# A change to a kernel

A Trainium2 kernel in raw Bass. Each change is traced through the code before it is run; then its result is given, and at the end why.

## The inputs

From the reference program:

~~~python
kernel_name = 'mk_adj_resnorm_d4_adj_r2_64a9f6'
~~~

The reference program's inputs, by name, type and shape:

~~~text
x: float32 [64, 128, 128]
adj: int32 [64, 128, 128]
nodemask: float32 [64, 128]
L0_gnn_W_fwd: float32 [128, 128]
L0_gnn_W_bwd: float32 [128, 128]
L0_gnn_W_loop: float32 [128, 128]
L0_gnn_Wg_fwd: float32 [128, 128]
L0_gnn_Wg_bwd: float32 [128, 128]
L0_gnn_Wg_loop: float32 [128, 128]
L0_gnn_b_fwd: float32 [39, 128]
L0_gnn_b_bwd: float32 [39, 128]
L0_gnn_b_loop: float32 [1, 128]
L0_gnn_bg_fwd: float32 [39, 128]
L0_gnn_bg_bwd: float32 [39, 128]
L0_gnn_bg_loop: float32 [1, 128]
L1_gnn_W: float32 [128, 128]
L1_gnn_a_1: float32 [128, 1]
L1_gnn_a_2: float32 [128, 1]
L1_gnn_a_12: float32 [128, 128]
L1_gnn_W_1: float32 [128, 128]
L1_gnn_W_2: float32 [128, 128]
L2_gnn_Wq: float32 [128, 128]
L2_gnn_bq: float32 [128]
L2_gnn_Wk: float32 [128, 128]
L2_gnn_bk: float32 [128]
L2_gnn_Wv: float32 [128, 128]
L2_gnn_bv: float32 [128]
L2_gnn_Wo: float32 [128, 128]
L2_gnn_bo: float32 [128]
L3_gnn_W: float32 [128, 128]
L3_gnn_a: float32 [32]
~~~

## The kernel

This version passes the check below. Parts that the changes do not touch are left out, as marked.

~~~python
from contextlib import ExitStack
import concourse.bass as bass
from concourse import mybir
F32 = mybir.dt.float32
BF16 = mybir.dt.bfloat16
I32 = mybir.dt.int32
ALU = mybir.AluOpType
ACT = mybir.ActivationFunctionType
AX = mybir.AxisListType
GRAPHS, N, D = 64, 128, 128
LAYERS = 4
G = 4
BATCHES = GRAPHS // G
W = G * D
HEADS = 8
HD = D // HEADS
HP = 32
HQ = 4
ALPHA = 0.2
EPS = 1e-5
MASKED = -1e30
LOWEST = -3e38
REL_LAST = 40
RELS = REL_LAST - 1
def need(eng, sem, value):
    if not isinstance(value, int) or value > 0:
        eng.wait_ge(sem, value)
def need_or(eng, sem, value, before, count):
    if isinstance(value, int) and value <= 0:
        eng.wait_ge(before, count)
    else:
        eng.wait_ge(sem, value)
SELECTOR_STEPS = (5, 7, 8, 9, 11, 12, 13, 17)
POOL_SET = 17
LEFT, ENTERED = (2, 4), 5
AHEAD, BEHIND = 4, 14
LAP, EARLY = 6, 2
def graph(t):
    return 0 <= t < GRAPHS
def real(b):
    return not isinstance(b, int) or 0 <= b < BATCHES
def every_batch(eng, body, before=False, after=0):
    for b in range(-1 if before else 0, BATCHES + after):
        body(b, b % 2, b // 2)
def later_layers(layer1, enter, layer2, layer3):
    for t in range(BATCHES + 1):
        layer1(t)
    enter()
    for t in range(1, ENTERED):
        layer2(t)
        if t in LEFT:
            layer1(BATCHES + 2 + LEFT.index(t))
    two_layers(layer2, layer3)
def two_layers(layer2, layer3):
    for t in range(ENTERED, GRAPHS):
        layer2(t)
    for t in range(GRAPHS + BEHIND):
        layer2(GRAPHS + t)
        layer3(t)
def build(nc, t, out):
    ctx = ExitStack()
    with ctx:
        def sb(name, shape, dt=F32):
            return ctx.enter_context(nc.sbuf_tensor(name, shape, dt))
        sems = {}
        def sem(name):
            if name not in sems:
                sems[name] = ctx.enter_context(nc.semaphore(name))
            return sems[name]
        def loaded(what, b):
            return (sem(f"{what}_loaded{b}"), 16) if b < BATCHES // 2 else (sem(f"loaded{b}"), 32)
        quad = ctx.enter_context(nc.psum_tensor("quad", [128, 2048], F32))
        pair = [quad[:, i * 1024:i * 1024 + 1024] for i in range(2)]
        pair += [ctx.enter_context(nc.psum_tensor(f"pair{i}", [128, 1024], F32))[:] for i in range(2, 4)]
        bank = [pair[i // 2][:, i % 2 * 512:i % 2 * 512 + 512] for i in range(8)]
        def cols(i, n=D):
            return slice(i * n, i * n + n)
# ... lines 78 to 84 left out
        NAT = ["L0_gnn_W_loop", "L0_gnn_Wg_loop", "L1_gnn_W", "L1_gnn_a_12", "L2_gnn_Wq", "L2_gnn_Wk",
# ... lines 86 to 110 left out
        bil = sb("bil", [128, 128])
        wa1 = sb("wa1", [128, 128])
        gT = {k: sb(f"gT_{k}", [128, 128]) for k in ("loop", "fwd", "bwd")}
        qT_w = sb("qT_w", [128, 128])
        kT_w = sb("kT_w", [128, 128])
        vT_w = sb("vT_w", [128, 128])
        oT_w = sb("oT_w", [128, 128])
        a3_prod = sb("a3_prod", [128, 2 * D])
        a3_sum = sb("a3_sum", [128, 2 * HEADS])
        wh_w = sb("wh_w", [128, D + 2 * HEADS])
        X = sb("X", [128, GRAPHS * D])
        mask1 = sb("mask1", [128, GRAPHS * N], BF16)
        mask2 = sb("mask2", [128, GRAPHS * N], BF16)
        top = sb("top", [128, BATCHES])
        topmost = sb("topmost", [128, 1])
        toprow = sb("toprow", [1, 1])
        flag = sb("flag", [1, 1], I32)
        gx = sb("gx", [128, D])[:]
        xg = sb("xg", [128, D])
        xT = [sb(f"xT{s}", [128, W]) for s in range(2)]
        yb = [sb(f"yb{s}", [128, W]) for s in range(4)]
        bn = [sb(f"bn{s}", [128, G * 6]) for s in range(2)]
        mv = [sb(f"mv{s}", [128, G * 3]) for s in range(2)]
        ln = [sb(f"ln{s}", [128, 2 * G]) for s in range(2)]
        loopm = [sb(f"loopm{s}", [128, W]) for s in range(2)]
        hg = [sb(f"hg{s}", [128, 2 * W]) for s in range(2)]
        vals = [sb(f"vals{s}", [128, W]) for s in range(2)]
        work = [sb(f"work{s}", [128, 2 * W]) for s in range(2)]
        uT = [hg[s][:, 0:W] for s in range(2)]
        y2 = [hg[s][:, W:2 * W] for s in range(2)]
        small_t = vals
        lk = [work[s][:, 0:W] for s in range(2)]
        e1 = loopm
        pT1 = [work[s][:, W:2 * W] for s in range(2)]
        elu = [sb(f"elu{s}", [128, W]) for s in range(2)]
        xw1 = [sb(f"xw1{s}", [128, W]) for s in range(2)]
        z1 = [sb(f"z1{s}", [128, W]) for s in range(2)]
        nm1 = [sb(f"nm1{s}", [128, G]) for s in range(2)]
        den1 = [sb(f"den1{s}", [128, G]) for s in range(2)]
        rd1 = [sb(f"rd1{s}", [128, G]) for s in range(2)]
        y2x = [sb(f"y2x{s}", [128, G * (D + 1)]) for s in range(2)]
        qT = [uT[s] for s in range(2)]
        arena = sb("arena", [128, 16 * W])
        adj = arena[:].bitcast(I32)
        P2 = [arena[:, cols(i, 2 * W)] for i in range(3)]
# ... lines 156 to 168 left out
        def v3(ap, a):
            return ap.rearrange("p (a c) -> p a c", a=a)
        def x_of(b):
            return X[:, bass.ts(b, W)]
        def adj_of(b):
            return adj[:, bass.ts(b, W)]
        def heads_of(mask, b, g):
            return mask[:, bass.ts(G * b + g, N)].unsqueeze(1).broadcast_to([128, HQ, N])
        def terms_of(b):
            return mask1[:, bass.ts(b % 2, (G - 1) * HEADS * N)]
        def graphs_of(b):
            return terms_of(b).rearrange("p (h g c) -> p g h c", h=HEADS, g=G - 1)
        def y_of(L, b):
            return yb[(b + 2) % 4 if L == 3 else b % 2]
        def z_of(g, n):
            return bank[6 + g // 2][:, g % 2 * (D + 1):g % 2 * (D + 1) + n]
        def first_k(b):
            return bank[1] if b < 0 else bank[7]
        def first_q(b):
            return bank[2] if b < 0 else bank[7]
        def rows_of(t):
            return RING3[t % 5]
        def attend_bank(g):
            return bank[7] if g < GRAPHS - 7 else bank[6]
        def turned(g):
            return pair[0] if g in (GRAPHS - 4, GRAPHS - 2) else pair[2]
        def pv_bank(g):
            return bank[6] if g < GRAPHS - 1 else bank[4]
        def proj(t):
            return bank[0] if t < 0 else bank[5] if t == 0 else bank[6]
        def out_bank(b):
            return bank[5] if b == BATCHES - 2 else bank[6]
        prep = []
        def add(dst, lhsT, rhs=None, after=-1):
            prep.append((dst, lhsT, rhs, after))
            return len(prep) - 1
# ... lines 205 to 227 left out
        def prep_bank(i):
            return bank[(1, 2, 6, 7)[i % 4]]
        def prep_copies(eng, copy, steps):
            for i in steps:
                dst = prep[i][0]
                eng.wait_ge(sem("prep_mm"), i + 1)
                copy(dst, prep_bank(i)[:, 0:dst.shape[-1]]).then_inc(sem("prep"), 1)
        def prep_pe(pe, steps):
            for i in steps:
                dst, lhsT, rhs, after = prep[i]
                need(pe, sem("prep"), max(after + 1, i - 3))
                o = prep_bank(i)[:, 0:dst.shape[-1]]
                if rhs is None:
                    last = nc.tensor.transpose(o, lhsT, identf[:])
                else:
                    last = nc.tensor.matmul(o, lhsT, rhs, start=True, stop=True)
                last.then_inc(sem("prep_mm"), 1)
            pe.wait_ge(sem("prep"), steps[-1] + 1)
# ... lines 246 to 251 left out
        rel = sb("rel", [128, 1])
        gmv, gbn, gln = mv[0][:, 0:2], bn[0][:, 0:6], vals[0][:, 2 * D:2 * D + 3]
        STEPS = GRAPHS * (RELS + 1)
        def read_flag(eng):
            eng.wait_ge(sem("flag_set"), 1)
            return eng.value_load(flag[0:1, 0:1], min_val=0, max_val=1)
        def if_general(eng, value, body):
            with eng.If(value > 0):
                eng.wait_ge(sem("L0_norm_done"), BATCHES)
                body(eng)
                eng.wait_ge(sem("G_again"), 16 * BATCHES)
        def general_steps(eng, step, bias=None):
            step(0, 0, True, 0)
            with eng.Fori(1, GRAPHS) as g:
                step(g, g, True, 0)
            with eng.Fori(0, RELS) as r:
                if bias:
                    bias(r)
                with eng.Fori(0, GRAPHS) as g:
                    step(GRAPHS * (r + 1) + g, g, False, r)
        def general_sync(sp, value):
            def body(sp):
                def bias(r):
                    sp.wait_ge(sem("G_hg"), GRAPHS * (r + 1))
                    for i, n in enumerate(("b_fwd", "bg_fwd", "b_bwd", "bg_bwd")):
                        src = t[f"L0_gnn_{n}"][bass.ds(r, 1), :].rearrange("a d -> (a d)").partition_broadcast(128)
                        sp.dma_start(gbias[:, cols(i)], src).then_inc(sem("G_bias"), 16)
                def load(i, g, loop, r):
                    need(sp, sem("G_sum"), i)
                    sp.dma_start(gx, t["x"][bass.ds(g, 1)].rearrange("g n d -> (g n) d")).then_inc(sem("G_x"), 16)
                    sp.dma_start(ga, t["adj"][bass.ds(g, 1)].rearrange("g n d -> (g n) d")).then_inc(sem("G_adj"), 16)
                general_steps(sp, load, bias)
                def again(g):
                    sp.wait_ge(sem("G_sum"), STEPS)
                    need(sp, sem("G_y"), g)
                    sp.dma_start(gx, t["x"][bass.ds(g, 1)].rearrange("g n d -> (g n) d")).then_inc(sem("G_x"), 16)
                    sp.wait_ge(sem("G_norm"), g + 1)
                    sp.dma_start(X[:, bass.ts(g, D)], xg[:]).then_inc(sem("G_kept"), 16)
# ... lines 290 to 296 left out
        def find_flag(dve):
            dve.wait_ge(sem("top_mm"), 1)
            nc.vector.tensor_reduce(toprow[:], bank[0][0:1, 0:128], AX.X, ALU.max).then_inc(sem("top_set"), 1)
            dve.wait_ge(sem("top_set"), 2)
            nc.vector.tensor_scalar(flag[:], toprow[:], 1.0, None, ALU.is_ge).then_inc(sem("flag_set"), 1)
# ... lines 302 to 306 left out
                def bias(r):
                    dve.wait_ge(sem("G_onehot"), GRAPHS * (r + 1))
                    dve.wait_ge(sem("G_bias"), 64 * (r + 1))
                    nc.vector.tensor_scalar(rel[:], rel[:], 1.0, None, ALU.add).then_inc(sem("G_rel"), 1)
# ... lines 311 to 353 left out
        def masks_of_heads(dve):
            dve.wait_ge(sem("params"), sems["n_params"])
            dve.wait_ge(sem("pool_ready"), 1)
            nc.vector.tensor_reduce(evenodd[:], headmask[:].rearrange("p (a b) -> p b a", b=2), AX.X, ALU.add)\
              .then_inc(sem("kmask_set"), 1)
            dve.wait_ge(sem("kmask_set"), 1)
            nc.vector.tensor_scalar(bk2[:], evenodd[:], qk_bias[:, 1:2], None, ALU.mult).then_inc(sem("kmask_set"), 1)
# ... lines 361 to 373 left out
        def general_act(act, value):
            def body(act):
                prep_copies(act, nc.scalar.copy, range(usual, len(prep)))
                def step(i, g, loop, r):
                    act.wait_ge(sem("G_hg"), i + 1)
                    gate = v3(ghg, 4)[:, 1:(2 if loop else 4):2, :]
                    nc.scalar.activation(gate, gate, ACT.Sigmoid).then_inc(sem("G_gate"), 1)
                general_steps(act, step)
            if_general(act, value, body)
# ... lines 383 to 406 left out
            def body(pool):
                def norm(g):
                    need(pool, sem("G_kept"), 16 * g)
                    pool.wait_ge(sem("G_stats"), g + 1)
                    nc.gpsimd.tensor_tensor(gln[:, 2:3], gln[:, 1:2], neghalf[:, 0:1], ALU.pow)
                    pool.drain()
                    nc.gpsimd.tensor_scalar(xg[:], yb[0][:, 0:D], gln[:, 0:1], gln[:, 2:3], ALU.add, ALU.mult)\
                      .then_inc(sem("G_norm"), 1)
                norm(0)
                with pool.Fori(1, GRAPHS) as g:
                    norm(g)
            if_general(pool, value, body)
        @block.sync
        def _(sp):
            for b in range(BATCHES):
                sp.dma_start(v3(x_of(b), G), t["x"][bass.ts(b, G)].rearrange("g n d -> n g d"))\
                  .then_inc(loaded("x", b)[0], 16)
                sp.dma_start(v3(adj_of(b), G), t["adj"][bass.ts(b, G)].rearrange("g n m -> n g m"))\
                  .then_inc(loaded("adj", b)[0], 16)
            general_sync(sp, read_flag(sp))
            sp.wait_ge(sem("pool_set"), POOL_SET)
            sp.wait_ge(sem("L1_logits_mm"), BATCHES)
            for i in range(2 * (G - 1)):
                sp.dma_start(graphs_of(i // (G - 1))[:, i % (G - 1)], v3(sel1[:], HEADS)).then_inc(sem("L3_terms"), 16)
            sp.wait_ge(sem("L3_terms"), 32 * (G - 1))
            def terms(b):
                sp.wait_ge(sem("L3_eT"), b + 1)
                need(sp, sem("L3_s_mm"), G * (b - 1))
                for part in range(3):
                    row = 32 * part + 2 * HEADS
                    sp.dma_start(terms_of(b)[row:row + 1, :].rearrange("p (h c) -> p h c", h=HEADS),
                                 eT[b % 2][32 * part:32 * part + HEADS, D:]).then_inc(sem("L3_terms"), 16)
            for b in range(4):
                terms(b)
            for b in range(BATCHES):
                if real(b + 4):
                    terms(b + 4)
                if b < BATCHES - 1:
                    sp.wait_ge(sem("L3_norm_done"), b + 1)
                    sp.dma_start(out[bass.ts(b, G)].rearrange("g n d -> n g d"), v3(x_of(b), G)).then_inc(sem("stored"), 16)
            sp.wait_ge(sem("last_norm"), 1)
            sp.dma_start(out[GRAPHS - G:GRAPHS - 1].rearrange("g n d -> n g d"), v3(x_of(BATCHES - 1)[:, 0:3 * D], G - 1))              .then_inc(sem("stored"), 16)
            sp.wait_ge(sem("last_norm"), 2)
            sp.dma_start(out[GRAPHS - 1], x_of(BATCHES - 1)[:, cols(G - 1)]).then_inc(sem("stored"), 16)
            sp.wait_ge(sem("stored"), 16 * (BATCHES + 1))
        def norm_pow(pool, L, b, s, turn):
            pool.wait_ge(sem(f"L{L}_stats_done"), b + 1)
            nc.gpsimd.tensor_tensor(ln[s][:, G:2 * G], ln[s][:, G:2 * G], neghalf[:], ALU.pow)\
              .then_inc(sem("rstd"), 1)
            pool.wait_ge(sem("rstd"), BATCHES * L + b + 1)
        def norm_scale(L, b, s, graphs):
            for g in graphs:
                last = nc.gpsimd.tensor_scalar(x_of(b)[:, cols(g)], y_of(L, b)[:, cols(g)], ln[s][:, g:g + 1],
                                               ln[s][:, G + g:G + g + 1], ALU.add, ALU.mult)
            if g == G - 1:
                last.then_inc(sem(f"L{L}_norm_done"), 1)
        def norm_pool(pool, L, b, s, turn):
            norm_pow(pool, L, b, s, turn)
            norm_scale(L, b, s, range(G))
        def y_slot_free(dve, L, b):
            if L == 3:
                if b in (2, 3):
                    dve.wait_ge(sem("L2_norm_done"), BATCHES - 3 + b)
                need(dve, sem("L3_norm_done"), b - 3)
            elif b < 2:
                if L > 0:
                    dve.wait_ge(sem(f"L{L - 1}_norm_done"), BATCHES - 1 + b)
            else:
                dve.wait_ge(sem(f"L{L}_norm_done"), b - 1)
        def stats_nodes(dve, L, b, s, graphs):
            dve.wait_ge(sem(f"L{L}_y_done"), b + 1)
            for g in graphs:
                nc.vector.bn_stats(bn[s][:, cols(g, 6)], y_of(L, b)[:, cols(g)])
        def stats_done(dve, L, s):
            dve.drain()
            for g in range(G):
                nc.vector.bn_aggr(mv[s][:, 3 * g:3 * g + 2], bn[s][:, cols(g, 6)])
            dve.drain()
            m = v3(mv[s][:], G)
            nc.vector.tensor_reduce(ln[s][:, 0:G], m[:, :, 0:1], AX.X, ALU.add, negate=True)
            nc.vector.tensor_reduce(ln[s][:, G:2 * G], m[:, :, 1:3], AX.X, ALU.add).then_inc(sem(f"L{L}_stats_done"), 1)
        def stats_dve(dve, L, b, s):
            stats_nodes(dve, L, b, s, range(G))
            stats_done(dve, L, s)
        @block.gpsimd
        def _(pool):
# ... lines 493 to 497 left out
            def select(out_, pattern, base, op=ALU.not_equal, fill=1.0, step=1):
                nonlocal steps
                nc.gpsimd.affine_select(out=out_, in_=out_, compare_op=op, fill=fill, base=base,
                                        pattern=pattern, channel_multiplier=step).then_inc(sem("pool_set"), 1)
                steps += 1
                pool.wait_ge(sem("pool_set"), steps)
# ... lines 504 to 523 left out
            def layer0(b, s, turn):
                if b == BATCHES - 1:
                    value.append(read_flag(pool))
                norm_pool(pool, 0, b, s, turn)
# ... lines 528 to 530 left out
            def layer1(t):
# ... lines 532 to 544 left out
                if real(b):
                    norm_scale(1, b, b % 2, range(G))
            def residual(b):
                pool.wait_ge(sem("L1_elu"), b + 1)
                nc.gpsimd.tensor_tensor(yb[b % 2][:], elu[b % 2][:], x_of(b), ALU.add)\
                  .then_inc(sem("L1_y_done"), 1)
            def enter():
                norm_pool(pool, 1, BATCHES - 3, (BATCHES - 3) % 2, 0)
                layer2(0)
                residual(BATCHES - 2)
            def selectors(k):
# ... lines 556 to 563 left out
                elif k % 2:
                    select(v3(sel2[:], HEADS), [[-1, HEADS], [0, 128]], -32 * (k // 2 - 1))
                else:
                    select(v3(sel1[:], HEADS), [[-1, HEADS], [0, 128]], -32 * (k // 2 - 1) - HEADS)
            def layer2(t):
                if t in SELECTOR_STEPS:
                    selectors(SELECTOR_STEPS.index(t))
                if graph(t):
                    pool.wait_ge(sem("L2_max"), t + 1)
                    nc.gpsimd.tensor_tensor(v3(P2[t % 3], HEADS), v3(P2[t % 3], HEADS),
                                            nmx2[t % 2][:].unsqueeze(2).broadcast_to([128, HEADS, N]), ALU.add)\
                      .then_inc(sem("L2_less_max"), 1)
                b, j = t // G, t % G
                if j == 2 and real(b):
                    if b == 0:
                        pool.wait_ge(sem("bo_set"), 1)
                    pool.wait_ge(sem("L2_xT_mm"), b + 1)
                    x = v3(x_of(b), G)
                    nc.gpsimd.tensor_tensor(x, x, bo2[:].unsqueeze(1).broadcast_to([128, G, D]), ALU.add)\
                      .then_inc(sem("L2_x_bo"), 1)
                b, j = t // G - 3, t % G
                if j == 3 and real(b):
                    norm_pow(pool, 2, b, b % 2, b // 2)
                    norm_scale(2, b, b % 2, (0, 1))
                if j == 0 and real(b - 1):
                    norm_scale(2, b - 1, (b - 1) % 2, (2, 3))
            def last_graphs(k, end):
                b, s = BATCHES - 1, (BATCHES - 1) % 2
                rstd = ln[s][:, G:2 * G]
                pool.wait_ge(sem("last_stats"), end)
                nc.gpsimd.tensor_tensor(rstd[:, k:end], rstd[:, k:end], neghalf[:, k:end], ALU.pow).then_inc(sem("rstd"), 1)
                pool.wait_ge(sem("rstd"), LAYERS * BATCHES - 1 + (2 if k else 1))
                for i in range(k, end):
                    last = nc.gpsimd.tensor_scalar(x_of(b)[:, cols(i)], y_of(3, b)[:, cols(i)], ln[s][:, i:i + 1],
                                                   rstd[:, i:i + 1], ALU.add, ALU.mult)
                last.then_inc(sem("last_norm"), 1)
            def layer3(t):
                if graph(t - 1):
                    pool.wait_ge(sem("L3_max"), t)
                    p = rows_of(t - 1)
                    nc.gpsimd.tensor_tensor(v3(p, HEADS), v3(p, HEADS),
                                            nmx2[(t - 1) % 2][:].unsqueeze(2).broadcast_to([128, HEADS, N]), ALU.subtract)\
                      .then_inc(sem("L3_less_max"), 1)
                b, j = t // G, t % G
                if j == 0 and real(b - 2) and b - 2 < BATCHES - 1:
                    pool.wait_ge(sem("L3_on"), G * (b - 1))
                    y = y_of(3, b - 2)
                    nc.gpsimd.tensor_tensor(y[:], y[:], x_of(b - 2), ALU.add).then_inc(sem("L3_y_done"), 1)
                if j == 3 and real(b - 2) and b - 2 < BATCHES - 1:
                    norm_pow(pool, 3, b - 2, b % 2, b // 2)
                    if t != GRAPHS - 1:
                        norm_scale(3, b - 2, b % 2, (0, 1))
                if j == 0 and real(b - 3) and b - 3 < BATCHES - 1:
                    norm_scale(3, b - 3, (b - 3) % 2, range(G) if t == GRAPHS else (2, 3))
                if t == GRAPHS + 5:
                    last_graphs(0, G - 1)
                if t == GRAPHS + 6:
                    last_graphs(G - 1, G)
            later_layers(layer1, enter, layer2, layer3)
        @block.scalar
        def _(act):
            def row(ap, n):
                return ap.rearrange("a n -> (a n)").partition_broadcast(128) if len(ap.shape) == 2 else ap.partition_broadcast(128)
            def col(ap):
                return ap.rearrange("n a -> n a") if len(ap.shape) == 2 else ap.unsqueeze(1)
            act.dma_start(nat["L0_gnn_W_loop"], t["L0_gnn_W_loop"][:, :]).then_inc(sem("L0_params"), 16)
            act.dma_start(nat["L0_gnn_Wg_loop"], t["L0_gnn_Wg_loop"][:, :]).then_inc(sem("L0_params"), 16)
            act.wait_ge(sem("pool_set"), 1)
            for part in range(3):
                at = slice(32 * part, 32 * part + 1)
                for half, n in enumerate(("b_loop", "bg_loop")):
                    act.dma_start(bias_rest[at, cols(half)], t[f"L0_gnn_{n}"][:, :]).then_inc(sem("bias_loaded"), 16)
            nc.scalar.activation(act_warm[:], minus_one[:], ACT.Sigmoid)
            loads = [(nat[n], t[n][:, :]) for n in NAT[2:]]
            loads += [(a_cols[:, 0:1], col(t["L1_gnn_a_1"])), (a_cols[:, 1:2], col(t["L1_gnn_a_2"])),
# ... lines 639 to 671 left out
            def exponential(b):
                act.wait_ge(sem("L1_less_max"), b + 1)
                need(act, sem("L1_pT_mm"), b - 1)
                nc.scalar.activation(e1[b % 2][:], lk[b % 2], ACT.Exp).then_inc(sem("L1_exp"), 1)
            def negative(b):
                act.wait_ge(sem("L1_z"), b + 1)
                need(act, sem("L1_y_done"), b - 1)
                nc.scalar.activation(elu[b % 2][:], z1[b % 2][:], ACT.Relu, bias=minus_one[:], scale=-1.0).then_inc(sem("L1_neg"), 1)
            def negative_exp(b):
                act.wait_ge(sem("L1_neg"), b + 1)
                nc.scalar.activation(elu[b % 2][:], elu[b % 2][:], ACT.Exp, scale=-1.0).then_inc(sem("L1_elu_exp"), 1)
            def transposed_out(b):
                act.wait_ge(sem("L1_pT_mm"), b + 1)
                need(act, sem("L1_z_mm"), b - 1)
                nc.scalar.copy(pT1[b % 2], bank[4]).then_inc(sem("L1_pT"), 1)
            def queries_in(b):
                act.wait_ge(sem("L2_xT_mm"), b + 1)
                if b == 0:
                    act.wait_ge(sem("L1_xw_mm"), BATCHES - 1)
                elif b == 1:
                    act.wait_ge(sem("L1_xw_mm"), BATCHES)
                else:
                    act.wait_ge(sem("L2_v_mm"), b - 1)
                nc.scalar.copy(xT[b % 2][:], proj(G * (b - 1))).then_inc(sem("L2_xT"), 1)
            def keys_out(b):
                act.wait_ge(sem("L2_k_mm"), b + 1)
                need(act, sem("L2_s_mm"), G * (b - 1))
                if b == 0:
                    act.wait_ge(sem("kmask_set"), 2)
                    act.wait_ge(sem("mask2_made"), BATCHES)
                k = kk[b % 2].rearrange("p (g e n) -> p e g n", g=G, e=2)
                for e in range(2):
                    last = nc.scalar.activation(k[:, e], v3(first_k(b - 1), G), ACT.Identity, bias=bk2[:, e:e + 1],
                                                scale=evenodd[:, e:e + 1])
                last.then_inc(sem("L2_k"), 1)
            def queries_out(b):
                act.wait_ge(sem("L2_q_mm"), b + 1)
                need(act, sem("L2_s_mm"), G * (b - 1))
                nc.scalar.activation(qT[b % 2], first_q(b - 1), ACT.Identity, bias=qk_bias[:, 2:3],
                                     scale=HD ** -0.5).then_inc(sem("L2_q"), 1)
            def enter():
                exponential(BATCHES - 1)
                keys_out(0)
                queries_out(0)
                transposed_out(BATCHES - 1)
                negative(BATCHES - 2)
                negative_exp(BATCHES - 2)
                layer2(0)
# ... lines 720 to 762 left out
            def slope(t):
                if graph(t):
                    act.wait_ge(sem("L3_s_mm"), t + 1)
                    need(act, sem("L3_max"), t - 1)
                    nc.scalar.activation(t3[t % 2], pair[t % 2], ACT.Relu, scale=ALPHA - 1.0).then_inc(sem("L3_scaled"), 1)
            def layer2(t):
# ... lines 769 to 792 left out
                if j == 3 and real(b + 1):
                    queries_out(b + 1)
                if graph(t - 3):
                    act.wait_ge(sem("L2_pv_mm"), t - 2)
                    need(act, sem("L2_out_mm"), t - 4)
                    nc.scalar.copy(oT[(t - 3) % 2][:], pv_bank(t - 3)[:, 0:2 * N]).then_inc(sem("L2_oT"), 1)
                if graph(t - 1):
                    act.wait_ge(sem("L2_less_max"), t)
                    p = P2[(t - 1) % 3]
                    nc.scalar.activation(p, p, ACT.Exp).then_inc(sem("L2_exp"), 1)
                if graph(t - 2):
                    act.wait_ge(sem("L2_pT_mm"), t - 1)
                    need(act, sem("L2_pv_mm"), t - 3)
                    nc.scalar.copy(pT2[t % 2], pair[2]).then_inc(sem("L2_pT"), 1)
            def values_out(b):
                act.wait_ge(sem("L3_v_mm"), b + 1)
                need(act, sem("L3_pv_mm"), G * (b - 1))
                nc.scalar.copy(vx[b % 2][:].rearrange("p (a c) -> p a c", c=HP)[:, :, 0:HD],
                               v3(bank[6], G * HEADS)).then_inc(sem("L3_v"), 1)
            def heads_out(g):
                act.wait_ge(sem("L3_pv_mm"), g + 1)
                need(act, sem("L3_out_mm"), g - 1)
                nc.scalar.copy(oT[g % 2][:], attend_bank(g)[:, 0:2 * N]).then_inc(sem("L3_oT"), 1)
            def exp_of(t):
                if graph(t):
                    act.wait_ge(sem("L3_less_max"), t + 1)
                    p = rows_of(t)
                    nc.scalar.activation(p, p, ACT.Exp).then_inc(sem("L3_exp"), 1)
            def layer3(t):
                g = t - 5
                if graph(g):
                    act.wait_ge(sem("L3_pT_mm"), g + 1)
                    need(act, sem("L3_pv_mm"), g - 1)
                    nc.scalar.copy(pT2[g % 2], turned(g)).then_inc(sem("L3_pT"), 1)
                if t >= GRAPHS:
                    exp_of(t - 3)
                b, k = (t + AHEAD - 1) // G, (t + AHEAD - 1) % G
                if real(b) and b > 0:
                    if k == 0 and b > 1:
                        act.wait_ge(sem("L3_xT_mm"), b + 1)
                        need(act, sem("L3_v_mm"), b - 1)
                        nc.scalar.copy(xT[b % 2][:], bank[6]).then_inc(sem("L3_xT"), 1)
                if t == 4:
                    values_out(1)
                if t >= EARLY:
                    slope(t)
                if graph(g):
                    heads_out(g)
                if t < GRAPHS:
                    exp_of(t - 3)
            later_layers(layer1, enter, layer2, layer3)
        def split_e(dve, b, o):
            e = v3(o[:, 0:G * 2 * HEADS], G)
            dve.wait_ge(sem("L3_e_mm"), b + 1)
            need(dve, sem("L3_eT_mm"), b)
            for part in range(3):
                at = v3(ep[:], G)[:, :, 32 * part:32 * part + 2 * HEADS]
                need(dve, sem("L3_split"), 5 * b + 2 * part)
                nc.vector.tensor_copy(at, e).then_inc(sem("L3_split"), 1)
                if part < 2:
                    dve.wait_ge(sem("L3_split"), 5 * b + 2 * part + 1)
                    nc.vector.tensor_tensor(e, e, at, ALU.subtract).then_inc(sem("L3_split"), 1)
        @block.vector
        def _(dve):
            for s in range(2):
                nc.vector.memset(v3(mv[s][:], G)[:, :, 2:3], EPS)
            nc.vector.memset(bias3[:], 0.0).then_inc(sem("dve_set"), 1)
            for s in range(2):
                nc.vector.memset(vx[s][:], 0.0).then_inc(sem("dve_set"), 1)
            dve.wait_ge(sem("dve_set"), 3)
            for s in range(2):
                nc.vector.memset(vx[s][:].rearrange("p (a c) -> p a c", c=HP)[:, :, HD:HD + 1], 1.0)
            dve.wait_ge(sem("dve_set"), 1)
            dve.wait_ge(sem("bias_loaded"), 96)
            for part in range(3):
                row = slice(32 * part, 32 * part + 1)
                nc.vector.tensor_copy(bias_part[:], bias_rest[:]).then_inc(sem("bias_split"), 1)
                dve.wait_ge(sem("bias_split"), 2 * part + 1)
                last = nc.vector.tensor_copy(v3(bias3[row, :], 2), bias_part[row, :].unsqueeze(1).broadcast_to([1, 2, 2 * D]))
                if part < 2:
                    last = nc.vector.tensor_tensor(bias_rest[:], bias_rest[:], bias_part[:], ALU.subtract)
                last.then_inc(sem("bias_split"), 1)
                if part < 2:
                    dve.wait_ge(sem("bias_split"), 2 * part + 2)
            def layer0(b, s, turn):
                if real(b):
# ... lines 879 to 890 left out
                if real(b - 1):
                    dve.wait_ge(sem("L0_z_mm"), b)
                    y_slot_free(dve, 0, b - 1)
                    nc.vector.scalar_tensor_tensor(yb[1 - s][:], bank[3], 0.0, x_of(b - 1), ALU.max, ALU.add)\
                      .then_inc(sem("L0_y_done"), 1)
                    if b == BATCHES - 1:
# ... lines 897 to 928 left out
            def elu_sum(b):
                s = b % 2
                dve.wait_ge(sem("L1_elu_exp"), b + 1)
                nc.vector.scalar_tensor_tensor(elu[s][:], z1[s][:], -1.0, elu[s][:], ALU.max, ALU.add)\
                  .then_inc(sem("L1_elu"), 1)
            def normalised(b):
                s = b % 2
                dve.wait_ge(sem("L1_z_mm"), b + 1)
                nc.vector.reciprocal(rd1[s][:].rearrange("p (i g) -> p i g", i=2), v3(pair[3], 2)[:, :, D:2 * D + 2:D + 1])\
                  .then_inc(sem("L1_rden"), 1)
                dve.wait_ge(sem("L1_rden"), b + 1)
                for g in range(G):
                    last = nc.vector.scalar_tensor_tensor(z1[s][:, cols(g)], z_of(g, D), rd1[s][:, g:g + 1],
                                                          xw1[s][:, cols(g)], ALU.mult, ALU.add)
                last.then_inc(sem("L1_z"), 1)
            def enter():
                stats_dve(dve, 1, BATCHES - 3, (BATCHES - 3) % 2)
                layer2(0)
                elu_sum(BATCHES - 2)
                normalised(BATCHES - 1)
            def terms_out(b):
                dve.wait_ge(sem("L3_eT_mm"), b + 1)
                need(dve, sem("L3_s_mm"), G * (b - 1))
                nc.vector.tensor_copy(eT[b % 2][:], bank[6].bitcast(BF16)[:, 0:W]).then_inc(sem("L3_eT"), 1)
            def leaky_max(t):
                if graph(t):
                    p = rows_of(t)
                    if 2 <= t <= 4:
# ... lines 957 to 966 left out
            def layer2(t):
# ... lines 968 to 972 left out
                if t == GRAPHS + 3:
                    terms_out(1)
                if graph(t):
                    p = P2[t % 3].rearrange("p (s e n) -> p s e n", s=4, e=2)
                    s = quad[:].rearrange("p (s e n) -> p s e n", s=4, e=4)[:, :, 0:2]
# ... lines 978 to 983 left out
                if j == 2 and real(b - 3):
                    stats_done(dve, 2, (b - 3) % 2)
                if graph(t):
                    dve.wait_ge(sem("L2_masked"), t + 1)
                    need(dve, sem("L2_less_max"), t - 1)
                    nc.vector.tensor_reduce(nmx2[t % 2][:], v3(P2[t % 3], HEADS), AX.X, ALU.max, negate=True)\
                      .then_inc(sem("L2_max"), 1)
                g = t - 4
                if graph(g):
                    o = bank[7][:, 0:2 * N].rearrange("p (h c) -> p h c", h=HEADS)
                    dve.wait_ge(sem("L2_out_mm"), g + 1)
                    nc.vector.reciprocal(rd3[g % 2][:], o[:, :, HD]).then_inc(sem("L2_rden"), 1)
                    if g % G == 0:
                        need(dve, sem("L2_onT_mm"), g // G - 1)
                    dve.wait_ge(sem("L2_rden"), g + 1)
                    nc.vector.tensor_tensor(v3(on[g // G % 2][:, cols(g % G)], HEADS), o[:, :, 0:HD],
                                            rd3[g % 2][:].unsqueeze(2).broadcast_to([128, HEADS, HD]), ALU.mult)\
                      .then_inc(sem("L2_on"), 1)
                if j < 2 and real(b - 3):
                    stats_nodes(dve, 2, b - 3, (b - 3) % 2, (2 * j, 2 * j + 1))
                last = b - 2 == BATCHES - 1
                if j == (0 if last else 2) and real(b - 2):
                    dve.wait_ge(sem("L2_onT_mm"), b - 1)
                    need(dve, sem("L2_o_mm"), b - 2)
                    nc.vector.tensor_copy(onT, out_bank(b - 2)).then_inc(sem("L2_onT"), 1)
                if j == (1 if last else 3) and real(b - 2):
                    dve.wait_ge(sem("L2_o_mm"), b - 1)
                    dve.wait_ge(sem("L2_x_bo"), b - 1)
                    y_slot_free(dve, 2, b - 2)
                    nc.vector.tensor_tensor(yb[b % 2][:], out_bank(b - 2), x_of(b - 2), ALU.add).then_inc(sem("L2_y_done"), 1)
            def last_graphs(k):
                b, s = BATCHES - 1, (BATCHES - 1) % 2
                y, m = y_of(3, b)[:, cols(k)], mv[s][:, 3 * k:3 * k + 3]
                if k == 0:
                    dve.wait_ge(sem("L3_norm_done"), BATCHES - 2)
                dve.wait_ge(sem("L3_on"), GRAPHS - G + k + 1)
                nc.vector.tensor_tensor(y, y, x_of(b)[:, cols(k)], ALU.add).then_inc(sem("last_y"), 1)
                dve.wait_ge(sem("last_y"), k + 1)
                nc.vector.bn_stats(bn[s][:, cols(k, 6)], y)
                dve.drain()
                nc.vector.bn_aggr(m[:, 0:2], bn[s][:, cols(k, 6)])
                dve.drain()
                nc.vector.tensor_reduce(ln[s][:, k:k + 1], m[:, 0:1], AX.X, ALU.add, negate=True)
                nc.vector.tensor_reduce(ln[s][:, G + k:G + k + 1], m[:, 1:3], AX.X, ALU.add).then_inc(sem("last_stats"), 1)
            def layer3(t):
                g = t - 6
                o = bank[7][:, 2 * N:4 * N].rearrange("p (h c) -> p h c", h=HEADS)
                if graph(g):
                    if g % G == 0:
                        y_slot_free(dve, 3, g // G)
                    dve.wait_ge(sem("L3_out_mm"), g + 1)
                    nc.vector.reciprocal(rd3[g % 2][:], o[:, :, HD]).then_inc(sem("L3_rden"), 1)
                    dve.wait_ge(sem("L3_rden"), g + 1)
                    nc.vector.tensor_tensor(v3(y_of(3, g // G)[:, cols(g % G)], HEADS), o[:, :, 0:HD],
                                            rd3[g % 2][:].unsqueeze(2).broadcast_to([128, HEADS, HD]), ALU.mult)\
                      .then_inc(sem("L3_on"), 1)
                b, k = (t + AHEAD - 1) // G, (t + AHEAD - 1) % G
                if k == 2 and real(b) and b > 1:
                    terms_out(b)
                b, j = t // G, t % G
                if t > EARLY:
                    leaky_max(t - 1)
                b, k = (t + AHEAD - 1) // G, (t + AHEAD - 1) % G
                if k == 3 and real(b) and b > 1:
                    dve.wait_ge(sem("L3_v_mm"), b + 1)
                    need(dve, sem("L3_pv_mm"), G * (b - 1))
                    nc.vector.tensor_copy(vx[b % 2][:].rearrange("p (a c) -> p a c", c=HP)[:, :, 0:HD],
                                          v3(bank[6], G * HEADS)).then_inc(sem("L3_v"), 1)
                if k == 1 and real(b) and b > 1:
                    split_e(dve, b, bank[6])
                b = t // G
                if j == 3 and real(b - 2) and b - 2 < BATCHES - 1:
                    stats_done(dve, 3, b % 2)
                if graph(g) and g >= GRAPHS - G:
                    last_graphs(g - GRAPHS + G)
                if j in (1, 2) and real(b - 2) and b - 2 < BATCHES - 1:
                    stats_nodes(dve, 3, b - 2, b % 2, (2 * j - 2, 2 * j - 1))
            later_layers(layer1, enter, layer2, layer3)
        @block.tensor
        def _(pe):
            mm = nc.tensor.matmul
            pe.wait_ge(sem("ident"), 1)
            pe.wait_ge(sem("L0_params"), 32)
            prep_pe(pe, range(first))
            def transposes(dst, src, n):
                for i in range(n):
                    last = nc.tensor.transpose(dst[:, cols(i)], src[:, cols(i)], identf[:])
                return last
            def layer0(b, s, turn):
                if real(b + 1):
                    pe.wait_ge(*loaded("x", b + 1))
                    need(pe, sem("L0_xT"), b + 1)
                    transposes(bank[0], x_of(b + 1), G).then_inc(sem("L0_xT_mm"), 1)
                if real(b):
                    pe.wait_ge(sem("L0_xT"), b + 1)
# ... lines 1079 to 1103 left out
            def layer1(t):
# ... lines 1105 to 1112 left out
                if real(t):
                    pe.wait_ge(sem("L0_norm_done"), t + 1)
                    need(pe, sem("L1_xT"), t)
                    transposes(bank[0], x_of(t), G).then_inc(sem("L1_xT_mm"), 1)
                if t == BATCHES:
                    pe.wait_ge(sem("L1_norm_done"), 1)
                    pe.wait_ge(sem("L1_xT"), BATCHES)
                    transposes(proj(-G), x_of(0), G).then_inc(sem("L2_xT_mm"), 1)
                if real(b):
                    pe.wait_ge(sem("L1_uT"), b + 1)
# ... lines 1123 to 1142 left out
            def turn_p(b):
                pe.wait_ge(sem("L1_exp"), b + 1)
                need(pe, sem("L1_pT"), b)
                transposes(bank[4], e1[b % 2], G).then_inc(sem("L1_pT_mm"), 1)
            def aggregate(b):
                pe.wait_ge(sem("L1_pT"), b + 1)
                pe.wait_ge(sem("L1_xw"), b + 1)
                need(pe, sem("L1_z"), b)
                for g in range(G):
                    last = mm(z_of(g, D + 1), pT1[b % 2][:, cols(g)], y2x[b % 2][:, cols(g, D + 1)], start=True, stop=True)
                last.then_inc(sem("L1_z_mm"), 1)
            def enter():
                turn_p(BATCHES - 1)
                pe.wait_ge(sem("L1_xw"), BATCHES)
                layer2(0)
                aggregate(BATCHES - 1)
            def scores(t):
                b, j = t // G, t % G
                if not graph(t):
                    return
                if j == 0:
# ... lines 1164 to 1182 left out
            def logit_terms(b, o):
                for i in range(G):
                    last = mm(o[:, cols(i, 2 * HEADS)], xT[b % 2][:, cols(i)], wh_w[:, D:], start=True, stop=True)
                last.then_inc(sem("L3_e_mm"), 1)
            def terms_back(b, o):
                pe.wait_ge(sem("L3_split"), 5 * (b + 1))
                for i in range(G):
                    last = nc.tensor.transpose(o.bitcast(BF16)[:, cols(i)], ep[:, cols(i)], identb[:])
                last.then_inc(sem("L3_eT_mm"), 1)
            def values(b, o):
                for i in range(G):
                    last = mm(o[:, cols(i)], xT[b % 2][:, cols(i)], wh_w[:, 0:D], start=True, stop=True)
                last.then_inc(sem("L3_v_mm"), 1)
            def back(b):
                if b < BATCHES - 2:
                    need(pe, sem("L2_oT"), G * (b + 2))
                elif b == BATCHES - 2:
                    pe.wait_ge(sem("L2_pT"), GRAPHS)
                else:
                    pe.wait_ge(sem("L3_v"), 2)
                pe.wait_ge(sem("L2_on"), G * (b + 1))
                transposes(out_bank(b), on[b % 2], G).then_inc(sem("L2_onT_mm"), 1)
            def project_out(b):
                pe.wait_ge(sem("L2_onT"), b + 1)
                for g in range(G):
                    last = mm(out_bank(b)[:, cols(g)], onT[:, cols(g)], oT_w[:], start=True, stop=True)
                last.then_inc(sem("L2_o_mm"), 1)
            def layer2(t):
# ... lines 1211 to 1299 left out
                if j == 0 and real(b + 1):
                    pe.wait_ge(sem("L1_norm_done"), b + 2)
                    need(pe, sem("L2_oT"), t - 2)
                    need(pe, sem("L2_y_done"), b - 2)
                    transposes(proj(t), x_of(b + 1), G).then_inc(sem("L2_xT_mm"), 1)
                if t == GRAPHS - 4:
                    pe.wait_ge(sem("L2_norm_done"), 1)
                    pe.wait_ge(sem("L2_oT"), t - 2)
                    pe.wait_ge(sem("L2_y_done"), b - 2)
                    transposes(proj(t), x_of(0), G).then_inc(sem("L3_xT_mm"), 1)
                if t == GRAPHS + 2:
                    back(BATCHES - 2)
# ... lines 1312 to 1319 left out
            def turn_over(g):
                if not graph(g):
                    return
                pe.wait_ge(sem("L3_exp"), g + 1)
                if g == GRAPHS - 4:
                    pe.wait_ge(sem("L3_max"), GRAPHS - 1)
                else:
                    need_or(pe, sem("L3_pT"), g - 1 if g > GRAPHS - 4 else g, sem("L2_y_done"), BATCHES - 1)
                for i in range(2):
                    last = transposes(turned(g)[:, cols(i, W)], rows_of(g)[:, cols(i, W)], HQ)
                last.then_inc(sem("L3_pT_mm"), 1)
            def layer3(t):
# ... lines 1332 to 1339 left out
                        need(pe, sem("L3_on"), g)
# ... lines 1341 to 1353 left out
                if graph(g):
                    pe.wait_ge(sem("L3_oT"), g + 1)
                    if g >= GRAPHS - 7:
                        pe.wait_ge(sem("L3_on"), g)
                    transposes(bank[7][:, 2 * N:4 * N], oT[g % 2], 2).then_inc(sem("L3_out_mm"), 1)
                b, k = (t + AHEAD) // G, (t + AHEAD) % G
                if real(b) and b > 0:
                    o = bank[6]
                    if k == 0:
# ... lines 1363 to 1366 left out
                        if b == 2:
                            pe.wait_ge(sem("L2_onT"), BATCHES)
                        transposes(o, x_of(b), G).then_inc(sem("L3_xT_mm"), 1)
                    if k == 1:
                        pe.wait_ge(sem("L3_xT"), b + 1)
# ... lines 1372 to 1382 left out
def kernel(**inputs):
# ... lines 1384 to 1388 left out
    for name, value in inputs.items():
        a = np.ascontiguousarray(value)
        arrays[f"in_{name}"] = a
        handles[name] = nc.dram_tensor(f"in_{name}", a.shape, mybir.dt.from_np(a.dtype), kind="ExternalInput").ap()
    out = nc.dram_tensor("out", (GRAPHS, N, D), F32, kind="ExternalOutput").ap()
# ... lines 1394 to 1397 left out
~~~

## The check

Each version is built for the chip and then run in the instruction-level simulator with its race detector on. The run must end, and the outputs must be finite and agree with the reference within bounds. A version can fail by a data race, a semaphore race, a deadlock, NaN or inf, wrong values, a read of memory that it has not written, or a refusal by the build. The simulator fills memory that was never written with NaN and refuses most reads of bytes that still belong to an earlier tile.

## Change 1, to the kernel above

~~~diff
--- before.py
+++ after.py
@@ -129,9 +129,9 @@
         xg = sb("xg", [128, D])
         xT = [sb(f"xT{s}", [128, W]) for s in range(2)]
         yb = [sb(f"yb{s}", [128, W]) for s in range(4)]
-        bn = [sb(f"bn{s}", [128, G * 6]) for s in range(2)]
-        mv = [sb(f"mv{s}", [128, G * 3]) for s in range(2)]
-        ln = [sb(f"ln{s}", [128, 2 * G]) for s in range(2)]
+        bn = [sb(f"bn{s}", [128, G * 6]) for s in range(3)]
+        mv = [sb(f"mv{s}", [128, G * 3]) for s in range(3)]
+        ln = [sb(f"ln{s}", [128, 2 * G]) for s in range(3)]
         loopm = [sb(f"loopm{s}", [128, W]) for s in range(2)]
         hg = [sb(f"hg{s}", [128, 2 * W]) for s in range(2)]
         vals = [sb(f"vals{s}", [128, W]) for s in range(2)]
@@ -588,7 +588,7 @@
                 if j == 0 and real(b - 1):
                     norm_scale(2, b - 1, (b - 1) % 2, (2, 3))
             def last_graphs(k, end):
-                b, s = BATCHES - 1, (BATCHES - 1) % 2
+                b, s = BATCHES - 1, 2
                 rstd = ln[s][:, G:2 * G]
                 pool.wait_ge(sem("last_stats"), end)
                 nc.gpsimd.tensor_tensor(rstd[:, k:end], rstd[:, k:end], neghalf[:, k:end], ALU.pow).then_inc(sem("rstd"), 1)
@@ -606,6 +606,9 @@
                       .then_inc(sem("L3_less_max"), 1)
                 b, j = t // G, t % G
                 if j == 0 and real(b - 2) and b - 2 < BATCHES - 1:
+                    if t == GRAPHS:
+                        norm_scale(3, b - 3, (b - 3) % 2, range(G))
+                        return
                     pool.wait_ge(sem("L3_on"), G * (b - 1))
                     y = y_of(3, b - 2)
                     nc.gpsimd.tensor_tensor(y[:], y[:], x_of(b - 2), ALU.add).then_inc(sem("L3_y_done"), 1)
@@ -614,7 +617,7 @@
                     if t != GRAPHS - 1:
                         norm_scale(3, b - 2, b % 2, (0, 1))
                 if j == 0 and real(b - 3) and b - 3 < BATCHES - 1:
-                    norm_scale(3, b - 3, (b - 3) % 2, range(G) if t == GRAPHS else (2, 3))
+                    norm_scale(3, b - 3, (b - 3) % 2, (2, 3))
                 if t == GRAPHS + 5:
                     last_graphs(0, G - 1)
                 if t == GRAPHS + 6:
@@ -836,7 +839,9 @@
                     values_out(1)
                 if t >= EARLY:
                     slope(t)
-                if graph(g):
+                if graph(g) and g != GRAPHS - 2:
+                    if g == GRAPHS - 1:
+                        heads_out(g - 1)
                     heads_out(g)
                 if t < GRAPHS:
                     exp_of(t - 3)
@@ -854,7 +859,7 @@
                     nc.vector.tensor_tensor(e, e, at, ALU.subtract).then_inc(sem("L3_split"), 1)
         @block.vector
         def _(dve):
-            for s in range(2):
+            for s in range(3):
                 nc.vector.memset(v3(mv[s][:], G)[:, :, 2:3], EPS)
             nc.vector.memset(bias3[:], 0.0).then_inc(sem("dve_set"), 1)
             for s in range(2):
@@ -1012,10 +1017,8 @@
                     y_slot_free(dve, 2, b - 2)
                     nc.vector.tensor_tensor(yb[b % 2][:], out_bank(b - 2), x_of(b - 2), ALU.add).then_inc(sem("L2_y_done"), 1)
             def last_graphs(k):
-                b, s = BATCHES - 1, (BATCHES - 1) % 2
+                b, s = BATCHES - 1, 2
                 y, m = y_of(3, b)[:, cols(k)], mv[s][:, 3 * k:3 * k + 3]
-                if k == 0:
-                    dve.wait_ge(sem("L3_norm_done"), BATCHES - 2)
                 dve.wait_ge(sem("L3_on"), GRAPHS - G + k + 1)
                 nc.vector.tensor_tensor(y, y, x_of(b)[:, cols(k)], ALU.add).then_inc(sem("last_y"), 1)
                 dve.wait_ge(sem("last_y"), k + 1)
@@ -1054,6 +1057,10 @@
                 b = t // G
                 if j == 3 and real(b - 2) and b - 2 < BATCHES - 1:
                     stats_done(dve, 3, b % 2)
+                if t == GRAPHS + 1:
+                    y = y_of(3, b - 2)
+                    dve.wait_ge(sem("L3_on"), G * (b - 1))
+                    nc.vector.tensor_tensor(y[:], y[:], x_of(b - 2), ALU.add).then_inc(sem("L3_y_done"), 1)
                 if graph(g) and g >= GRAPHS - G:
                     last_graphs(g - GRAPHS + G)
                 if j in (1, 2) and real(b - 2) and b - 2 < BATCHES - 1:
~~~

### Trace

1. Hunks in order.
 - `bn`, `mv`, `ln`: three SBUF slots each instead of two.
 - Pool `last_graphs`: `s` becomes 2 (was 1); touches `ln[2]`, `rstd`, `last_stats`, `last_norm`.
 - Pool `layer3`, t == 64: after L3_less_max, runs `norm_scale(3, 13, 1, range(G))` and returns; the y add for batch 14 on Pool goes away.
 - The later `range(G) if t == GRAPHS` becomes `(2, 3)`.
 - Act `layer3`: `heads_out(62)` moves from t = 67 to t = 68, just before `heads_out(63)`.
 - Vector: memset of EPS for three `mv` slots.
 - Vector `last_graphs`: `s = 2`, the wait on L3_norm_done >= 14 removed.
 - Vector `layer3` at t == 65: y add of batch 14, increments L3_y_done.

2. Space. Growth per partition: bn 24*4 = 96, mv 12*4 = 48, ln 8*4 = 32, so 176 bytes. The total cannot be formed with lines 78-110 and 156-168 left out, and growth is small. Does `gmv = mv[0][:, 0:2]`, `gbn`, `gln` change? They name slot 0 and `vals[0]`; unaffected.

3. Pool at t = 64: b = 16, j = 0. `graph(63)` holds, so the L3_less_max for graph 63 is done first. Then `real(14)` and 14 < 15: true; t == GRAPHS, so norm_scale(3, 13, 1, 0..3) and return. Skipped on that trip: the add, j == 3 (false), `real(b - 3)` j == 0 (its work was taken over), and t == 69/70 (false). Thus only the add is dropped. At t = 63: b = 15, j = 3, batch 13: norm_pow with s = 15 % 2 = 1, no scale as t == GRAPHS - 1. `(b - 3) % 2` at b = 16 is 13 % 2 = 1: slot 1 agrees. rstd was waited for in norm_pow at t = 63. L3_norm_done becomes 14.
 For other t at j == 0, (2, 3) was already used. At t = 68: b = 17, `real(15)` but 15 < 15 is false; `b - 3` = 14: norm_scale(14, slot 0, (2, 3)). At t = 67: b = 16, j = 3: norm_pow(14, s = 0), t != 63, scale (0, 1). Fine.

4. Vector at t = 65: b = t // G = 16, y = y_of(3, 14) = yb[(16) % 4] = yb[0]. Wait L3_on >= 4 * 15 = 60. Vector itself increments L3_on for g = t - 6. At t = 65 the top of layer3 handles g = 59, bringing L3_on to 60. The add stands later in the same call, so the wait is met by earlier work on the same engine. No deadlock. The attention write to yb[0] columns for g = 59 is ordered by that semaphore.
 Operands: yb[0] [128,512] and x_of(14) [128,512], both F32 SBUF, starting partition 0; legal.

5. Who else touches yb[0] or x_of(14)? x_of(14) as layer 2's output was written by Pool norm_scale(2, 14): norm_scale (0,1) when t // 4 - 3 = 14, j = 3, i.e. layer2 t = 71; (2, 3) at layer2 t = 72. Layer2(GRAPHS + t'), so t' = 7, 8. L2_norm_done reaches 15 there. Previously Pool read x_of(14) in its own order. Does Vector have a wait covering L2_norm_done >= 15? y_slot_free(3, b): for b = 2 it waits L2_norm_done >= 16 - 3 + 2 = 15; for b = 3, >= 16. Those run at g = 8 and g = 12, layer3 t = 14 and 18, long before t = 65. So Vector has observed all of layer 2's norms; x_of(14) and x_of(15) are both covered directly.
 Writes to x_of(14) later: norm_scale(3, 14) on Pool after stats 14, after L3_y_done 15.

6. The L3_y_done semaphore has now two incrementers: Pool for batches 0..13, Vector for 14. Waiters: stats_nodes waits L3_y_done >= b + 1. Could Vector's increment fill the count for batch 13 (wait 14)? Pool's add for batch 13 is at t = 60 (b = 15). Vector waits L3_y_done >= 14 in stats_nodes for batch 13 at t // 4 = 15, j = 1, t = 61, and again at t = 62. Vector's own increment comes at t = 65, after that wait, so value is 14 before it. Ordered. Vector's stats_nodes for batch 14 at t = 65: in the call, the new add stands before the `j in (1, 2)` block; wait L3_y_done >= 15 is met by the add just above. Any other waiter? y_slot_free uses L3_norm_done; the printed waits on L3_y_done are in stats_nodes alone.

7. Pool norm_pow for batch 14 at t = 67 waits L3_stats_done >= 15, from Vector stats_done at t = 67 (j == 3, b - 2 = 14, slot 0). `rstd` increments: norm_pow waits 16 * 3 + 14 + 1 = 63; last_graphs(0, 3) waits 64 - 1 + 1 = 64; then 65 for k = 3. Unchanged.

8. Removed wait on L3_norm_done >= 14 in Vector `last_graphs(0)`: g = 60, t = 66. Its protection: slot 1 of bn/mv/ln, in which batch 13's ln[1] is read by Pool's norm_scale. With slot 2 nothing else uses it: printed users index `b % 2`, `s` 0 or 1. mv[2] cols 2 filled by the memset. Does that memset get ordered before bn_aggr/tensor_reduce on Vector reading mv[2][:, 3k+2]? The start-up memset is the same engine, followed by semaphore waits on later instructions such as `dve_set`, and many drains (stats_done) before use. dve.drain completes all earlier Vector work. Closed.
 Did that wait also protect yb for batch 15? y_of(3, 15) = yb[17 % 4] = yb[1]. y_slot_free(3, 15) at g = 60 waits L3_norm_done >= 12, batch 11 being the prior user of yb[1]: 13 % 4 = 1. Covered. Batch 14's yb[0] had y_slot_free(3, 14): L3_norm_done >= 11 for batch 10. Covered.

9. bn[0]/mv[0]/ln[0] for batch 14: stats_nodes at t = 65 writes bn[0], earlier reader stats_done(12) on Vector with drains. ln[0] written at t = 67 by stats_done; earlier reader Pool's norm_scale(12), ending at t = 64? Batch 12: b = 14 gives t = 59 scale (0, 1), then j == 0 with b - 3 = 12, t = 60 for (2, 3), L3_norm_done 13. What orders Vector's ln[0] write at t = 67 after that? Formerly the Pool add for 14 came after those scales and stats_nodes waited L3_y_done 15; also L3_norm_done 14 at t = 66. Now both have gone. Is there a wait by Vector on something Pool did after norm_scale(12)? In Pool's t = 60: order in layer3(60) is less_max(59), add of batch 13 (L3_y_done 14), then norm_scale(12, (2, 3)). So L3_y_done 14 does not cover it. At t = 61 Pool does L3_less_max for graph 60. Act's exp_of(60) waits L3_less_max >= 61, then PE turn_over(60) waits L3_exp 61, pT, pv, oT, out, and Vector at g = 60 (t = 66) waits L3_out_mm >= 61.

10. So the chain: Pool norm_scale(12, 2..3) issue, then less_max(60) on Pool. The Trainium skill says the queues of VectorE, ScalarE and GpSimd are strict FIFO, though it warns that consecutive Pool instructions are no barrier between Q7 cores: each core runs its share of N+1 after its own share of N. Instruction less_max(60) completes only when all eight cores are done with it, and each core takes its share in order, so its completion implies the earlier scale's shares are finished. Semaphore completion of less_max(60) therefore covers norm_scale(12). Vector at g = 60 waits L3_out_mm >= 61 at t = 66, before the write of ln[0] at t = 67. Closed.

11. Similarly at t = 64: norm_scale(13) follows less_max(63), and ln[1] is not rewritten afterwards by Vector; yb[(15) % 4 = 3] not rewritten. x_of(13) store waits L3_norm_done >= 14. Closed.

12. Pool's last_graphs writes x_of(15) after `last_stats`; reads ln[2] and yb[1]. Vector wrote ln[2][k] and ln[2][G + k], the increment being on the last reduce; the first reduce precedes in FIFO. The Vector add of k = 3 reads x_of(15) cols 3 while Pool writes cols 0..2: disjoint. rstd 0..2 and ln[2] col 3, col 7 disjoint.

13. Act move: at t = 67 g = 62 no heads_out; at t = 68 g = 63: pT copy (L3_pT_mm 64, L3_pv_mm >= 62), then exp_of(65) nothing, slope nothing, heads_out(62), heads_out(63). Deadlock check: at t = 68 the pT copy of 63 now precedes heads_out(62). It needs L3_pT_mm 64, i.e. PE turn_over(63), which waits L3_exp 64 (Act t = 66) and `need_or(L3_pT, 62)`. When PE issues turn_over(63) relative to its out transpose of graph 62, which waits L3_oT >= 63 in order, matters. If PE does the L3_out transposes for g = 62 before turn_over(63), the PE waits for oT 63, Act waits for pT_mm 64: a cycle.

14. PE layer3 is partly unprinted (1332-1339, 1341-1353). Printed: `if graph(g): pe.wait_ge(sem("L3_oT"), g + 1)` with the out transposes. The g offset and turn_over's place there are not shown. Act's own sequence has pT(g) then heads_out(g) at the same t, so pv(g) follows pT(g) on PE. In the old order, Act did pT(62), oT(62), pT(63), oT(63). For PE to keep pace it would plausibly do turn_over(g + 1) ahead of out(g): the banks `turned` alternate to pair[0] for graphs 60 and 62 precisely so that turn_over runs ahead. `need_or` for g = 63 waits L3_pT >= 62 only, so turn_over(63) may run before pT(62) is copied, which argues for issue ahead of pv(62).

15. Bank check: `attend_bank(62)` and (63) are both bank[6] (g >= 57), and `pv_bank` is layer 2's. Does the pv matmul of 63 in bank[6] wait for oT(62)? The pv(63) wait is unprinted. PE out(62) waits L3_oT >= 63 and out(63) waits L3_on >= 63. If pv(63) is issued after out(62), the order holds, since Act gives oT(62) after pT(63) without needing pv(63). heads_out(62) waits L3_pv_mm 63, needs L3_out_mm >= 61; heads_out(63) needs L3_pv_mm 64, L3_out_mm >= 62. oT[g % 2] slots are guarded.

16. Vector at t = 68 waits L3_out_mm >= 63 for g = 62; Act's oT(62) does not wait on that. last_graphs(2) and (3) follow; no new cycle in the printed lines.

17. Weighing. The riskiest new access is Vector's write of ln[0] at t = 67, closed by Pool FIFO through less_max(60) to L3_out_mm >= 61. The remaining risk is the hidden PE order of turn_over(63) against out(62); the lookahead in `turned` and `need_or` makes it likely ahead. The detector's view of two incrementers on L3_y_done is closed by Vector's own wait for 14. The forecast is a pass.

Verdict before the run: it passes the check (chance of passing: 77 in 100).

### Result

The version passed the check. It also gave the right result on a Trainium2 chip.

## Why change 1 passed

A near version read memory that it had not written, or went out of bounds:

~~~text
RuntimeError: Attempt to read data for sbuf tensor mv2 (id: 69) accessed memory that's partially uninitialized
~~~

From that version to this one:

~~~diff
--- before.py
+++ after.py
@@ -840,5 +840,7 @@
                 if t >= EARLY:
                     slope(t)
-                if graph(g):
+                if graph(g) and g != GRAPHS - 2:
+                    if g == GRAPHS - 1:
+                        heads_out(g - 1)
                     heads_out(g)
                 if t < GRAPHS:
@@ -858,5 +860,5 @@
         @block.vector
         def _(dve):
-            for s in range(2):
+            for s in range(3):
                 nc.vector.memset(v3(mv[s][:], G)[:, :, 2:3], EPS)
             nc.vector.memset(bias3[:], 0.0).then_inc(sem("dve_set"), 1)
~~~

The new third slot `mv[2]` is where this change breaks most easily. Vector's `last_graphs` now uses `s = 2`, and `bn_aggr` writes only `m[:, 0:2]`, two of the three columns per graph. The third is then read by `nc.vector.tensor_reduce(ln[s][:, G + k:G + k + 1], m[:, 1:3], ...)`, which adds EPS to the variance. In the printed code only `nc.vector.memset(v3(mv[s][:], G)[:, :, 2:3], EPS)` fills that column, under `for s in range(3)`.

The near version kept `range(2)`, so the column of `mv2` was never written. Its message says just that: the read of `mv2` was "partially uninitialized", the aggregated columns being there and the EPS column not. The rule comes from the message and the code: every byte that a Vector input such as this one covers must have a writer first.

The near version also differs in the `heads_out` hunk, which does not touch `mv2`.

Vector's `dve.drain()` calls stand between the memset and the read. The dropped wait `dve.wait_ge(sem("L3_norm_done"), BATCHES - 2)` is harmless for slot storage, because batch 13's statistics stay in slot 1 and batch 15's go to slot 2.

The trace in hindsight. The forecast was right. Step 8 decided it: it found that the memset fills column 2 of `mv[2]` and that drains precede the read, which is the exact point where the near version failed. Steps 3 to 6, on the early return, the moved add and the two incrementers of `L3_y_done`, agree with the printed lines when recounted. Steps 13 to 15 rested on left-out PE lines: the place of `turn_over(63)` against the output transpose of graph 62 was inferred. The passing run settles that no deadlock arises there. Step 10's chain also leaned on unprinted PE waits between `L3_exp` and `L3_out_mm`.

To carry over. When a change adds a slot to a buffer that is partly filled once at start-up, check that the start-up loop covers the new slot for every column a later operand reads.
